# A change to a kernel

A Trainium2 kernel in raw Bass for eight cores. Each change is traced through the code before it is run; then its result is given, and at the end why.

## The inputs

From the reference program:

~~~python
kernel_name = 'mk_seq_postln_d1_jaxref_1024_ab2f21'
~~~

The reference program's inputs, by name, type and shape, before any split over the cores:

~~~text
L0_attn_x: float32 [4, 4096, 1024]
L0_attn_wq: float32 [1024, 1024]
L0_attn_wk: float32 [1024, 1024]
L0_attn_wv: float32 [1024, 1024]
L0_attn_wgq: float32 [1024, 512]
L0_attn_wgk: float32 [1024, 512]
L0_attn_wgv: float32 [1024, 512]
L0_attn_r_out_w: float32 [512, 1024]
L0_attn_gate_local_w: float32 [16, 64]
L0_attn_gate_remote_w: float32 [16, 64]
L0_attn_w_out: float32 [1024, 1024]
L0_ffn_router_w: float32 [8, 1024]
L0_ffn_router_b: float32 [8]
L0_ffn_lang_w: float32 [4, 1024]
L0_ffn_lang_b: float32 [4]
L0_ffn_w1: float32 [8, 1024, 4096]
L0_ffn_b1: float32 [8, 4096]
L0_ffn_w2: float32 [8, 4096, 1024]
L0_ffn_b2: float32 [8, 1024]
~~~

## The kernel

This version passes the check below. Parts that the changes do not touch are left out, as marked.

~~~python
from contextlib import ExitStack
import numpy as np
import ml_dtypes
import concourse.bass as bass
import concourse.mybir as mybir
from concourse.bass_utils import run_bass_kernel_spmd
F32 = mybir.dt.float32
BF16 = mybir.dt.bfloat16
I32 = mybir.dt.int32
AF = mybir.ActivationFunctionType
ALU = mybir.AluOpType
AX = mybir.AxisListType.X
BF16NP = ml_dtypes.bfloat16
D = 1024
# ... lines 15 to 51 left out
def build_program():
# ... lines 53 to 92 left out
    with es:
# ... lines 94 to 103 left out
        PS = es.enter_context(nc.psum_tensor("ps", [128, 4096], F32))
        PB = [PS[:, 512 * i:512 * i + 512] for i in range(8)]
# ... lines 106 to 115 left out
        wo_t = sba("wo_t", [128, 8192], BF16)
# ... lines 117 to 124 left out
        x1bb = sba("x1bb", [128, D], BF16)
# ... lines 126 to 128 left out
        id_f = sba("id_f", [128, 128], F32)
# ... lines 130 to 136 left out
        ln_s = sba("ln_s", [128, 8], F32)
# ... lines 138 to 165 left out
        x1_tc = [x1_t0, x1_t1]
# ... lines 167 to 171 left out
        combT = sba("combT", [128, D], BF16)
# ... lines 173 to 275 left out
        t_wo = sem("t_wo")
        t_x1t = sem("t_x1t")
        t_rt = sem("t_rt")
# ... lines 279 to 290 left out
        s_x1 = sem("s_x1")
        s_x1b = sem("s_x1b")
        s_x1t = sem("s_x1t")
# ... lines 294 to 318 left out
        v_x1t = sem("v_x1t")
        v_lg = sem("v_lg")
        v_rl = sem("v_rl")
        v_oh = sem("v_oh")
        v_pos = sem("v_pos")
# ... lines 324 to 336 left out
        def tensor_program(t):
            t.wait_ge(d_id, 32)
            def x_transposes(k, n):
# ... lines 340 to 345 left out
                for dc in range(8):
                    ins = t.transpose(bank[:, :].bitcast(BF16)[:, dc * 128:(dc + 1) * 128],
                                      xb[n % XR][:, dc * 128:(dc + 1) * 128], id_b[:, :])
                ins.then_inc(t_xt, 1)
            def pooled(i):
                j = i - 2
                t.wait_ge(d_xb[i % XR], 16 * (i // XR + 1))
                for nh in range(2):
                    ins = t.matmul(PB[6 + nh][0:64, :], poolw[:, 62 - 2 * j:126 - 2 * j],
                                   xb[i % XR][:, nh * 512:(nh + 1) * 512], start=(j == 0), stop=(j == 31))
# ... lines 356 to 360 left out
            def keys(G, first, mc, lo, n):
                bank = proj_bank(G, first)
                for kc in range(8):
                    ins = t.matmul(bank[:, 0:n], W0[:, kc * 1024 + mc * 128:kc * 1024 + mc * 128 + 128],
                                   xT[:, kc * 1280 + lo:kc * 1280 + lo + n], start=(kc == 0), stop=(kc == 7))
                ins.then_inc(t_p, 1)
            def queries(G, first, dc, lo):
                bank = proj_bank(G, first)
                for kc in range(8):
                    ins = t.matmul(bank[:, :], W1[:, kc * 1024 + dc * 128:kc * 1024 + dc * 128 + 128],
                                   xT[:, kc * 1280 + lo:kc * 1280 + lo + 512], start=(kc == 0), stop=(kc == 7))
                ins.then_inc(t_p, 1)
            def vals(G, first, pos, nh):
                bank = proj_bank(G, first)
                for kc in range(8):
                    ins = t.matmul(bank[:, :], xT[:, kc * 1280 + pos * 128:kc * 1280 + pos * 128 + 128],
                                   W0[:, kc * 1024 + nh * 512:kc * 1024 + nh * 512 + 512],
                                   start=(kc == 0), stop=(kc == 7))
                ins.then_inc(t_p, 1)
            def gates():
                for tt in range(8):
                    for kc in range(8):
                        ins = t.matmul(PB[4][:, tt * 32:(tt + 1) * 32],
                                       QT[:, kc * 1024 + tt * 128:kc * 1024 + tt * 128 + 128],
                                       Wg[:, kc * 32:(kc + 1) * 32], start=(kc == 0), stop=(kc == 7))
                ins.then_inc(t_gate, 1)
            def lat_queries(m, p, lo):
                for kc in range(8):
                    ins = t.matmul(PB[p][:, :], W1[:, kc * 512 + p * 128:kc * 512 + p * 128 + 128],
                                   xT[:, kc * 1280 + lo:kc * 1280 + lo + 512], start=(kc == 0), stop=(kc == 7))
# ... lines 391 to 393 left out
                t.wait_ge(s_gq, z + 1)
                if z >= 2:
                    t.wait_ge(s_le, z - 1)
                t.matmul(PB[4 + p % 2][:, :], GKbd[:, p * 128:(p + 1) * 128], GQT[:, p * 512:(p + 1) * 512],
                         start=True, stop=True).then_inc(t_ls, 1)
            def lat_values(m, p):
                z = 4 * m + p
                t.wait_ge(v_lm, z + 1)
                if z >= 1:
                    t.wait_ge(v_lat, z)
                t.matmul(PB[6][:, :], onesbd[:, :], eP[z % 2][:, :], start=True, stop=True)
                t.matmul(PB[7][:, :], GVbd[:, p * 128:(p + 1) * 128], eP[z % 2][:, :],
                         start=True, stop=True).then_inc(t_ll, 1)
            def lat_out(m, i):
                tc = 4 * m + i
                if i >= 2:
                    t.wait_ge(v_rem, tc - 1)
                for nh in range(2):
                    for p in range(4):
                        ins = t.matmul(PB[2 * (i % 2) + nh][:, :],
                                       latT[:, p * 512 + i * 128:p * 512 + i * 128 + 128],
                                       ro_t[:, p * 1024 + nh * 512:p * 1024 + nh * 512 + 512],
                                       start=(p == 0), stop=(p == 3))
                ins.then_inc(t_rem, 1)
            def latent(b):
                for n in range(2):
                    m = 2 * b + n
                    lo = 512 * n + (256 if b == 0 else 0)
                    if n == 1:
                        t.wait_ge(v_rem, 4 * m)
                    lat_queries(m, 0, lo)
                    lat_queries(m, 1, lo)
                    lat_scores(m, 0)
                    lat_queries(m, 2, lo)
                    lat_scores(m, 1)
                    lat_values(m, 0)
                    lat_queries(m, 3, lo)
                    lat_scores(m, 2)
                    lat_values(m, 1)
                    lat_scores(m, 3)
                    lat_values(m, 2)
                    lat_values(m, 3)
                    t.wait_ge(v_lat, 4 * m + 4)
                    for i in range(4):
                        lat_out(m, i)
            def scores(tc, h):
                u = 16 * tc + h
                if u >= 3:
                    t.wait_ge(s_ex, u - 2)
                po = 64 * (h % 2)
                for c in range(3):
                    pos = ring(tc - 2 + c)
                    ins = t.matmul(PB[u % 3][:, c * 128:(c + 1) * 128],
                                   KT[po:po + 64, (h // 2) * 1280 + pos * 128:(h // 2) * 1280 + pos * 128 + 128],
                                   QT[po:po + 64, (h // 2) * 1024 + (tc % 8) * 128:
                                      (h // 2) * 1024 + (tc % 8) * 128 + 128], start=True, stop=True)
                ins.then_inc(t_st, 1)
            def values(tc, h):
                u = 16 * tc + h
                g = 0 if h < 6 else (1 if h < 11 else 2)
                first = PVG[g][0]
                gp = 3 * tc + g
                t.wait_ge(v_mk, u + 1)
                if h == first and gp >= 2:
                    t.wait_ge(v_pvg, gp - 1)
                for c in range(3):
                    pos = ring(tc - 2 + c)
                    ins = t.matmul(PB[3 + gp % 2][:, (h - first) * 65:(h - first) * 65 + 65],
                                   Pt[u % 4][:, c * 128:(c + 1) * 128],
                                   V[:, pos * 1040 + h * 65:pos * 1040 + h * 65 + 65],
                                   start=(c == 0), stop=(c == 2))
                ins.then_inc(t_pv, 1)
            def heads_transposed(tc):
                t.wait_ge(v_pvg, 3 * tc + 3)
                if tc >= 1:
                    t.wait_ge(v_x1t, tc)
                bank = PB[5][:, :].bitcast(BF16)
                for dc in range(8):
                    ins = t.transpose(bank[:, dc * 128:(dc + 1) * 128],
# ... lines 473 to 512 stand in the diff
                t.matmul(PB[7][:, 64:96], tri[:, 128:256], cumx[:, :], start=False,
                         stop=True).then_inc(t_pos, 1)
            def local(b):
                t.wait_ge(v_rem, 8 * b + 8)
# ... lines 517 to 532 stand in the diff
                values(8 * b + 7, 15)
            for i in range(10):
                x_transposes(i, i)
                if i >= 2:
                    pooled(i)
            G = 0
            t.wait_ge(v_xt, 10)
            t.wait_ge(d_wk, 16)
            def other_tokens(G):
                if G % 2 == 0 and G < 48:
                    pooled(10 + G // 2)
            for lo, n in ((0, 512), (512, 512), (1024, 256)):
                for mc in range(8):
                    keys(G, 0, mc, lo, n)
                    other_tokens(G)
                    G += 1
            t.wait_ge(d_wq, 16)
            for n in range(2):
                for dc in range(8):
                    queries(G, 0, dc, 256 + 512 * n)
                    other_tokens(G)
                    G += 1
            t.wait_ge(d_wv, 16)
            for pos in range(10):
                for nh in range(2):
                    vals(G, 0, pos, nh)
                    other_tokens(G)
                    G += 1
            t.wait_ge(d_wg, 16)
            t.wait_ge(v_p, NP0)
            gates()
            t.wait_ge(v_xp, 1)
            bank = PB[5][:, :].bitcast(BF16)
            for dc in range(8):
                ins = t.transpose(bank[:, dc * 64:(dc + 1) * 64], xpb[0:64, dc * 128:(dc + 1) * 128],
                                  id_b[0:64, 0:64])
            ins.then_inc(t_xp, 1)
            t.wait_ge(v_xpT, 1)
            t.wait_ge(d_wgk, 16)
            for gc in range(4):
                for kc in range(8):
                    ins = t.matmul(PB[6][:, gc * 128:(gc + 1) * 128],
                                   wgk_t[:, kc * 512 + gc * 128:kc * 512 + gc * 128 + 128],
                                   xpT2[:, kc * 128:(kc + 1) * 128], start=(kc == 0), stop=(kc == 7))
            ins.then_inc(t_gk, 1)
            t.wait_ge(d_wgv, 16)
            for kc in range(8):
                ins = t.matmul(PB[7][:, :], xpT2[:, kc * 128:(kc + 1) * 128],
                               wgv_t[:, kc * 512:(kc + 1) * 512], start=(kc == 0), stop=(kc == 7))
            ins.then_inc(t_gv, 1)
            t.wait_ge(d_wgq, 16)
            t.wait_ge(d_const, 16 * 9)
            t.wait_ge(v_gk, 1)
            t.wait_ge(v_gv, 1)
            t.wait_ge(s_gate, 1)
            t.wait_ge(d_ro, 16)
            latent(0)
            local(0)
            t.wait_ge(s_ex, 128)
            t.wait_ge(v_pvg, 24)
            for k in range(10, 18):
                x_transposes(k, k + 24)
            t.wait_ge(v_xt, 18)
            t.wait_ge(d_wk2, 16)
            def last_tiles(k):
                if k == 0:
                    x1_transposed(6)
                elif k == 1:
                    heads_transposed(7)
                elif k == 2:
                    router(6)
                elif k == 4:
                    out_proj(7)
                elif k == 11:
                    x1_transposed(7)
                elif k == 13:
                    router(7)
            for n in range(2):
                for mc in range(8):
# ... lines 612 to 615 left out
            for n in range(2):
                for dc in range(8):
                    queries(G, NP0, dc, 512 * n)
                    G += 1
            t.wait_ge(d_wv2, 16)
            for pos in range(8):
                for nh in range(2):
                    vals(G, NP0, pos, nh)
# ... lines 624 to 628 left out
            t.wait_ge(v_lg, 8)
            latent(1)
            local(1)
            x1_transposed(14)
            heads_transposed(15)
            router(14)
            out_proj(15)
            x1_transposed(15)
            router(15)
            positions(3)
            t.wait_ge(v_pos, 4)
            t.matmul(PB[7][:, 96:104], tri[:, 128:256], cumb[:, :], start=True,
                     stop=True).then_inc(t_cnt, 1)
            def transposed_tokens(s):
                for u in range(NSUB):
# ... lines 644 to 649 left out
                    for kc in range(8):
                        ins = t.transpose(bank[:, kc * 128:(kc + 1) * 128],
                                          xg[k][:, kc * 128:(kc + 1) * 128], id_b[:, :])
                    ins.then_inc(t_xT, 1)
            transposed_tokens(0)
            for g in range(NE):
                for j in range(SG):
                    s = g * SG + j
                    t.wait_ge(v_xT, NSUB * (s + 1))
                    for c in range(4):
# ... lines 660 to 662 left out
                        for q in (2 * c, 2 * c + 1):
                            if 8 * s + q >= 4:
                                t.wait_ge(s_gelu, 8 * s + q - 3)
                            for fq in range(4):
                                f8 = 4 * (q % 2) + fq
                                for kc in range(8):
                                    ins = t.matmul(PB[q % 4][:, fq * 128:(fq + 1) * 128],
                                                   w1A[:, c * 8192 + (f8 * 8 + kc) * 128:
                                                       c * 8192 + (f8 * 8 + kc) * 128 + 128],
                                                   xTs[s % 2][:, kc * BT:(kc + 1) * BT],
                                                   start=(kc == 0), stop=(kc == 7))
# ... lines 674 to 676 left out
                for j in range(SG):
                    s = g * SG + j
                    t.wait_ge(s_gelu, 8 * (s + 1))
                    for u in range(NSUB):
# ... lines 681 to 687 left out
                        for c in range(4):
# ... lines 689 to 692 left out
                            for f8 in range(8):
                                f = 8 * c + f8
                                for nh in range(2):
                                    ins = t.matmul(PB[bank + nh][:, :],
                                                   hT[j][:, f * BT + u * 128: f * BT + u * 128 + 128],
                                                   w2B[:, c * 8192 + f8 * 1024 + nh * 512:
                                                       c * 8192 + f8 * 1024 + nh * 512 + 512],
# ... lines 700 to 704 left out
        def vector_program(v):
# ... lines 706 to 724 left out
            def query_copy(G, dc, n):
                v.wait_ge(t_p, G + 1)
                v.tensor_copy(QT[:, dc * 1024 + n * 512:dc * 1024 + (n + 1) * 512],
                              PB[G % 4][:, :]).then_inc(v_p, 1)
            def value_copy(G, pos, nh):
                v.wait_ge(t_p, G + 1)
                v.tensor_copy(V[:, pos * 1040 + nh * 520:pos * 1040 + nh * 520 + 520]
# ... lines 732 to 811 left out
            def heads_copy(tc):
                v.wait_ge(t_ct, tc + 1)
                v.tensor_copy(combT[:, :], PB[5][:, :].bitcast(BF16)).then_inc(v_ct, 1)
            def residual(tc):
                v.wait_ge(t_wo, tc + 1)
                v.wait_ge(d_xre[tc % 2], 16 * (tc // 2 + 1))
                v.scalar_tensor_tensor(x1_tc[tc % 2][:, :], x1_tc[tc % 2][:, :], 1.0, PS[:, 3072:4096],
                                       ALU.mult, ALU.add, accum_out=ln_s[:, 0:1]).then_inc(v_sum, 1)
                v.wait_ge(v_sum, tc + 1)
                v.tensor_scalar(ln_s[:, 1:2], ln_s[:, 0:1], -1.0 / 1024, None, ALU.mult).then_inc(v_nm1, 1)
            def shift(tc):
                v.wait_ge(s_rsd, tc + 1)
                v.wait_ge(v_nm1, tc + 1)
                v.tensor_tensor(ln_s[:, 5:6], ln_s[:, 1:2], ln_s[:, 4:5], ALU.mult).then_inc(v_nmr1, 1)
            def x1_copy(tc):
                v.wait_ge(t_x1t, 2 * tc + 1)
                v.tensor_copy(x1Tf[:, 0:512], PB[5][:, :]).then_inc(v_x1t, 1)
            def logits(tc):
                v.wait_ge(t_rt, tc + 1)
                v.tensor_tensor(lg[:, (tc % 4) * 12:(tc % 4) * 12 + 12], PB[7][:, 0:12], lrb[:, :],
                                ALU.add).then_inc(v_lg, 1)
# ... lines 833 to 848 left out
                own += 1
                v.wait_ge(v_own, own)
                v.tensor_tensor(e8(rl)[:, :, 0:4], lp3[:, :, 0:4], lp3[:, :, 1:5], ALU.add)
                v.tensor_tensor(e8(rl)[:, :, 4:8], lp3[:, :, 0:4], lp3[:, :, 1:5], ALU.add).then_inc(v_own, 1)
                own += 1
                v.wait_ge(v_own, own)
                v.scalar_tensor_tensor(e8(rl), e8(rl), 0.1, lg3[:, :, 4:12], ALU.mult, ALU.add).then_inc(v_rl, 1)
                return own
            def best(own, dst, mx, src):
                v.reduce_max(mx[:, :], e8(src), axis=AX).then_inc(v_own, 1)
                own += 1
                v.wait_ge(v_own, own)
                v.tensor_tensor(e8(key), e8(src), over(mx[:, :], 8), ALU.is_ge).then_inc(v_own, 1)
                own += 1
                v.wait_ge(v_own, own)
                v.tensor_tensor(e8(key), e8(key), w8, ALU.mult).then_inc(v_own, 1)
                own += 1
                v.wait_ge(v_own, own)
                v.reduce_max(s4[:, :], e8(key), axis=AX).then_inc(v_own, 1)
                own += 1
                v.wait_ge(v_own, own)
                v.tensor_tensor(e8(dst), e8(key), over(s4[:, :], 8), ALU.is_ge).then_inc(v_own, 1)
                own += 1
                v.wait_ge(v_own, own)
                return own
            def choices(own, b):
                v.wait_ge(s_e8, b + 1)
                v.reduce_sum(s4[:, :], e8(p8), axis=AX).then_inc(v_own, 1)
                own += 1
                v.wait_ge(v_own, own)
                v.reciprocal(r4[:, :], s4[:, :]).then_inc(v_own, 1)
                own += 1
                v.wait_ge(v_own, own)
                v.tensor_tensor(e8(p8), e8(p8), over(r4[:, :], 8), ALU.mult).then_inc(v_own, 1)
                own += 1
                v.wait_ge(v_own, own)
                own = best(own, oh1, m1, p8)
                v.scalar_tensor_tensor(rl[:, :], oh1[:, :], -2.0, p8[:, :], ALU.mult, ALU.add).then_inc(v_own, 1)
                own += 1
                v.wait_ge(v_own, own)
                own = best(own, oh2, m2, rl)
                v.tensor_tensor(ohb[:, :], oh1[:, :], oh2[:, :], ALU.add)
                v.tensor_copy(cumx[:, 0:8], cumb[:, :])
                v.tensor_tensor(s4[:, :], m1[:, :], m2[:, :], ALU.add).then_inc(v_own, 1)
                own += 1
                v.wait_ge(v_own, own)
                v.reciprocal(r4[:, :], s4[:, :]).then_inc(v_own, 1)
                own += 1
                for k in range(3):
                    v.wait_ge(v_own, own)
                    v.tensor_tensor(cumx[:, 8 * k + 8:8 * k + 16], cumx[:, 8 * k:8 * k + 8],
                                    ohb[:, 8 * k:8 * k + 8], ALU.add).then_inc(v_own, 1)
                    own += 1
                v.wait_ge(v_own, own)
                v.tensor_tensor(cumb[:, :], cumx[:, 24:32], ohb[:, 24:32], ALU.add).then_inc(v_oh, 1)
                pw3 = pw[:, 8 * b:8 * b + 8].rearrange("p (t k) -> p t k", k=2)
                v.tensor_tensor(pw3[:, :, 0], m1[:, :], r4[:, :], ALU.mult)
                v.tensor_tensor(pw3[:, :, 1], m2[:, :], r4[:, :], ALU.mult).then_inc(v_own, 1)
                own += 1
                v.wait_ge(v_own, own)
                return own
            def places(own, b):
                v.wait_ge(t_pos, b + 1)
                v.tensor_tensor(e8(posx), PB[7][:, 64:96].rearrange("p (t c) -> p t c", c=8),
                                cst[:, C_E2048:C_E2048 + 8].unsqueeze(1).to_broadcast((128, 4, 8)),
                                ALU.add).then_inc(v_pos, 1)
                v.wait_ge(v_pos, b + 1)
                vv3 = vv[:, 8 * b:8 * b + 8].rearrange("p (t k) -> p t k", k=2)
                v.tensor_tensor(key[:, :], posx[:, :], oh1[:, :], ALU.mult)
                v.tensor_tensor(rl[:, :], posx[:, :], oh2[:, :], ALU.mult).then_inc(v_own, 1)
                own += 1
                v.wait_ge(v_own, own)
                v.reduce_sum(vv3[:, :, 0], e8(key), axis=AX)
                v.reduce_sum(vv3[:, :, 1], e8(rl), axis=AX).then_inc(v_own, 1)
                own += 1
                v.wait_ge(v_own, own)
                v.tensor_copy(vi[:, 8 * b:8 * b + 8], vv[:, 8 * b:8 * b + 8]).then_inc(v_vi, 1)
                return own
            def local(own, b):
# ... lines 928 to 946 stand in the diff
                    if h == 7:
                        own = heads(own, tc, 0)
                    elif h == 12:
                        own = heads(own, tc, 1)
                    elif h == 1 and tc % 8 >= 1:
                        own = heads(own, tc - 1, 2)
                return heads(own, 8 * b + 7, 2)
            for k in range(10):
                x_copy(k)
            G = 0
            for lo, n in ((0, 512), (512, 512), (1024, 256)):
                for mc in range(8):
                    key_copy(G, mc, lo, n)
                    G += 1
            for n in range(2):
                for dc in range(8):
                    query_copy(G, dc, n)
                    G += 1
            for pos in range(10):
                for nh in range(2):
                    value_copy(G, pos, nh)
                    G += 1
            v.wait_ge(d_const, 16 * 9)
            v.wait_ge(t_pool, 32)
            v.tensor_copy(xpb[0:64, :], PS[0:64, 3072:4096]).then_inc(v_xp, 1)
            own = gate_values(own, 0)
            v.wait_ge(t_xp, 1)
            xp3 = PB[5][:, :].bitcast(BF16)[:, 0:512].rearrange("p (k c) -> p k c", c=64)
            xpT3 = xpT2[:, :].rearrange("p (k c) -> p k c", c=128)
            v.tensor_copy(xpT3[:, :, 0:64], xp3)
            v.tensor_copy(xpT3[:, :, 64:128], xp3).then_inc(v_xpT, 1)
            for bank, dst, done, out in ((PB[6], GKbd, t_gk, v_gk), (PB[7], GVbd, t_gv, v_gv)):
                v.wait_ge(done, 1)
                for r in (0, 64):
                    ins = v.tensor_copy(dst[r:r + 64, :].rearrange("p (g c) -> p g c", c=128)[:, :, r:r + 64],
                                        bank[r:r + 64, :].rearrange("p (g c) -> p g c", c=128)[:, :, r:r + 64])
                ins.then_inc(out, 1)
            own = latent(own, 0)
            own = local(own, 0)
            for k in range(10, 18):
                x_copy(k)
            for n in range(2):
                for mc in range(8):
                    key_copy(G, mc, 512 * n, 512)
                    k = G - NP0
                    G += 1
                    if k == 1:
                        x1_copy(6)
                    elif k == 2:
                        heads_copy(7)
                    elif k == 3:
                        logits(6)
                    elif k == 6:
                        residual(7)
                    elif k == 8:
                        shift(7)
                    elif k == 12:
                        x1_copy(7)
                    elif k == 14:
                        logits(7)
            for n in range(2):
                for dc in range(8):
                    query_copy(G, dc, n)
                    G += 1
            for pos in range(8):
                for nh in range(2):
                    value_copy(G, pos, nh)
                    G += 1
            own = gate_values(own, 1)
            own = latent(own, 1)
            own = local(own, 1)
            x1_copy(14)
            heads_copy(15)
            logits(14)
            residual(15)
            shift(15)
            x1_copy(15)
            logits(15)
            own = languages(own, 3)
            own = choices(own, 3)
            own = places(own, 3)
# ... lines 1028 to 1276 left out
                v.wait_ge(v_own, own)
                v.scalar_tensor_tensor(ce8, r8, float(CAP) - 0.5, ce8, ALU.is_ge, ALU.mult).then_inc(v_own, 1)
                own += 1
                v.wait_ge(v_own, own)
                v.tensor_tensor(yi[:, lo:lo + 8], v8, ce8, ALU.add).then_inc(v_yi, 1)
                v.wait_ge(v_yi, lo // 8 + 1)
                return own
            v.tensor_scalar(frb[:, :], fr[:, :], float(BT), None, ALU.mult).then_inc(v_own, 1)
            own += 1
            for g in range(NE):
                for j in range(SG):
                    s = g * SG + j
                    v.wait_ge(d_b1, 16 * SG * (g + 1))
                    for q in range(8):
                        v.wait_ge(t_h, 8 * s + q + 1)
                        v.tensor_tensor(PB[q % 4][:, :].rearrange("p (f c) -> p f c", c=BT),
                                        PB[q % 4][:, :].rearrange("p (f c) -> p f c", c=BT),
                                        b1s[j][:, 4 * q:4 * q + 4].unsqueeze(2).to_broadcast((128, 4, BT)),
                                        ALU.add).then_inc(v_hb, 1)
                        if q == 3 and j + 1 < SG:
                            token_copy(s + 1)
                for k in range(NUNIT):
                    i = g * NUNIT + k
                    s = g * SG + k // NSUB
                    if k == NUNIT - 1 and g + 1 < NE:
                        token_copy(s + 1)
                    v.wait_ge(t_s2, 4 * i + 4)
                    v.wait_ge(d_b2, 16 * (s + 1))
                    if i >= 2:
                        v.wait_ge(d_y[i % 2], 16 * (i // 2))
                    for nh in range(2):
                        v.tensor_tensor(yst[i % 2][:, nh * 512:(nh + 1) * 512], PB[4 + 2 * (k % 2) + nh][:, :],
                                        b2s[:, nh * 512:(nh + 1) * 512], ALU.add).then_inc(v_y, 1)
                    if g == 0 and k < 4:
                        own = answer_rows(own, 8 * k)
            for i in range(NT):
                xr = w1A[:, :].bitcast(F32)[:, i * 1024:(i + 1) * 1024]
                g1 = w2B[:, :].bitcast(F32)[:, (i % 8) * 2048:(i % 8) * 2048 + 1024]
                g2 = w2B[:, :].bitcast(F32)[:, (i % 8) * 2048 + 1024:(i % 8) * 2048 + 2048]
                o = 8 * (i % 4)
                v.wait_ge(d_xr, 64)
                v.wait_ge(d_g[i % 8], 32 * (i // 8 + 1))
                v.scalar_tensor_tensor(xr, g1, pw[:, 2 * i:2 * i + 1], xr, ALU.mult, ALU.add).then_inc(v_own, 1)
                own += 1
                v.wait_ge(v_own, own)
                v.scalar_tensor_tensor(xr, g2, pw[:, 2 * i + 1:2 * i + 2], xr, ALU.mult, ALU.add,
                                       accum_out=st2[:, o:o + 1]).then_inc(v_t, 1)
                v.wait_ge(v_t, i + 1)
                v.tensor_scalar(st2[:, o + 1:o + 2], st2[:, o:o + 1], -1.0 / 1024, None, ALU.mult).then_inc(v_nm, 1)
                v.wait_ge(s_rsd2, i + 1)
                v.wait_ge(v_nm, i + 1)
                v.tensor_tensor(st2[:, o + 5:o + 6], st2[:, o + 1:o + 2], st2[:, o + 4:o + 5],
                                ALU.mult).then_inc(v_nmr, 1)
        def scalar_program(s):
            s.wait_ge(v_init, 7)
            def gate_exp(b):
                s.wait_ge(t_gate, b + 1)
                if b >= 1:
                    s.wait_ge(v_gate, b)
                s.activation(gexp[:, :], PB[4][:, 0:256], AF.Exp, scale=-1.0).then_inc(s_gate, 1)
            def lat_query_copy(m, p):
                z = 4 * m + p
                s.wait_ge(t_gq, z + 1)
                if z >= 4:
                    s.wait_ge(t_ls, z - 3)
                s.activation(GQT[:, p * 512:(p + 1) * 512], PB[p][:, :], AF.Identity).then_inc(s_gq, 1)
            def lat_exp(m, p):
                z = 4 * m + p
                s.wait_ge(t_ls, z + 1)
                if z >= 2:
                    s.wait_ge(t_ll, z - 1)
                s.activation(eP[z % 2][:, :], PB[4 + p % 2][:, :], AF.Exp, scale=0.125).then_inc(s_le, 1)
            def latent(b):
                for m in (2 * b, 2 * b + 1):
                    lat_query_copy(m, 0)
                    lat_query_copy(m, 1)
                    lat_exp(m, 0)
                    lat_query_copy(m, 2)
                    lat_exp(m, 1)
# ... lines 1356 to 1377 stand in the diff
            def lang_exp(b):
                s.wait_ge(v_lg, 4 * b + 4)
                s.activation(lp[:, :].rearrange("p (t c) -> p t c", c=5)[:, :, 0:4],
                             lg[:, :].rearrange("p (t c) -> p t c", c=12)[:, :, 0:4], AF.Exp).then_inc(s_e4, 1)
            def router_exp(b):
                s.wait_ge(v_rl, b + 1)
                s.activation(p8[:, :], rl[:, :], AF.Exp).then_inc(s_e8, 1)
            def local(b):
                for u in range(128 * b, 128 * b + 128):
                    tc, h = u // 16, u % 16
                    s.wait_ge(t_st, u + 1)
# ... lines 1389 to 1417 stand in the diff
            for sl in range(NSLOT):
                j = sl % SG
                if sl >= SG:
                    s.wait_ge(t_s2, 4 * NSUB * (sl - SG + 1))
                for q in range(8):
                    s.wait_ge(v_hb, 8 * sl + q + 1)
                    s.activation(hT[j][:, q * 4 * BT:(q + 1) * 4 * BT], PB[q % 4][:, :],
                                 AF.Gelu).then_inc(s_gelu, 1)
            for i in range(NT):
                xr = w1A[:, :].bitcast(F32)[:, i * 1024:(i + 1) * 1024]
                o = 8 * (i % 4)
                s.wait_ge(v_nm, i + 1)
                s.activation(hT[0][:, 0:1024], xr, AF.Square, bias=st2[:, o + 1:o + 2],
                             accum_out=st2[:, o + 2:o + 3]).then_inc(s_sq2, 1)
                s.wait_ge(s_sq2, i + 1)
                s.activation(st2[:, o + 3:o + 4], st2[:, o + 2:o + 3], AF.Ln, scale=1.0 / 1024,
                             bias=eps_c[:, :]).then_inc(s_ln2, 1)
                s.wait_ge(s_ln2, i + 1)
                s.activation(st2[:, o + 4:o + 5], st2[:, o + 3:o + 4], AF.Exp, scale=-0.5).then_inc(s_rsd2, 1)
                s.wait_ge(v_nmr, i + 1)
                s.activation(xr, xr, AF.Identity, scale=st2[:, o + 4:o + 5],
                             bias=st2[:, o + 5:o + 6]).then_inc(s_out, 1)
        def gpsimd_program(g):
            bc_list = g.to_reg(NE * 2048 - 1)
            bc_tok = g.to_reg(2047)
            bc_b1 = g.to_reg(NE * 128 - 1)
            bc_b2 = g.to_reg(NE - 1)
            bc_w = g.to_reg(NE * 512 - 1)
            bc_p = [g.to_reg(max(gr, 1) * 512 - 1) for gr in range(NE)]
            bc_wf = g.to_reg(NE * 2048 - 1)
            bc_y = g.to_reg(NSLOT * BT - 1)
            def x_load(n):
                i = n if n < 34 else n - 24
                if n in (8, 9):
                    g.wait_ge(t_xt, n - 7)
                elif n >= 10:
                    g.wait_ge(t_pool, n - 9)
                g.dma_start(xb[n % XR][:, :], x_comb[i, :, :]).then_inc(d_xb[n % XR], 16)
            def cast(i):
                e, c, k = i // 16, (i // 4) % 4, i % 4
                r = (4 * e + c) * 128
                if i >= 2:
                    g.wait_ge(d_cast[i % 2], 16 * (i // 2))
                g.dma_start(w1s[r:r + 128, :].rearrange("p (a b) -> (p a) b", b=2048)[128 * k:128 * k + 128, :],
                            w1_in[e, c, :, :].rearrange("p (a b) -> (p a) b", b=2048)[128 * k:128 * k + 128, :]
                            ).then_inc(d_cast[i % 2], 16)
            for n in range(4):
                x_load(n)
            g.dma_start(W0[:, :], wk_in).then_inc(d_wk, 16)
            for n in range(4, 10):
                x_load(n)
            g.dma_start(W1[:, :], wq_in).then_inc(d_wq, 16)
            g.dma_start(Wg[:, :], wg_in).then_inc(d_wg, 16)
            for n in range(10, 18):
                x_load(n)
            g.dma_start(wgk_t[:, :], wgk_in).then_inc(d_wgk, 16)
            g.dma_start(wgv_t[:, :], wgv_in).then_inc(d_wgv, 16)
            g.dma_start(ro_t[:, :], ro_in).then_inc(d_ro, 16)
            for n in range(18, 30):
                x_load(n)
            g.wait_ge(t_p, 24)
            g.wait_ge(d_wks, 16)
            g.dma_start(W0[:, :], wv_in).then_inc(d_wv, 16)
            for n in range(30, 34):
                x_load(n)
            g.wait_ge(t_p, 40)
            g.wait_ge(d_wqs, 16)
            g.dma_start(W1[:, 0:4096], wgq_in).then_inc(d_wgq, 16)
            g.dma_start(wo_t[:, :], wo_in).then_inc(d_wo, 16)
            for n in range(34, 42):
                x_load(n)
            def scatter(b, i):
                g.wait_ge(v_vi, b + 1)
                for n in range(8 * b, 8 * b + 8):
                    if n >= 1:
                        g.wait_ge(d_ids, 16 * n)
                    g.indirect_dma_start(idtab, bass.IndirectOffsetOnAxis(ap=vi[:, n:n + 1], axis=0),
                                         tokid[:, (n // 2) * 16:(n // 2) * 16 + 16], None,
                                         bounds_check=bc_list, oob_is_err=False).then_inc(d_ids, 16)
# ... lines 1497 to 1619 left out
        def sync_program(y):
            y.dma_start(id_b[:, :], identb_in).then_inc(d_id, 16)
            y.dma_start(poolw[:, :], poolw_in).then_inc(d_id, 16)
            y.dma_start(id_f[:, :], ident_in).then_inc(d_const, 16)
# ... lines 1624 to 1634 left out
            y.dma_start(x1_tc[0][:, :], x_comb[2, :, :]).then_inc(d_xre[0], 16)
# ... lines 1636 to 1648 left out
            y.dma_start(x1_tc[1][:, :], x_comb[3, :, :]).then_inc(d_xre[1], 16)
# ... lines 1650 to 1653 left out
            for tc in range(NT):
# ... lines 1655 to 1659 left out
                y.wait_ge(s_x1, tc + 1)
                y.dma_start(x1s[tc, :, :], x1_tc[tc % 2][:, :]).then_inc(d_x1, 16)
                y.wait_ge(s_x1b, tc + 1)
                y.dma_start(x1b[tc * 128:(tc + 1) * 128, :], x1bb[:, :]).then_inc(d_x1b, 16)
                if tc + 2 < NT:
                    y.wait_ge(t_x1t, 2 * tc + 2)
                    y.wait_ge(d_x1, 16 * (tc + 1))
                    y.dma_start(x1_tc[tc % 2][:, :], x_comb[4 + tc, :, :]).then_inc(d_xre[tc % 2], 16)
# ... lines 1668 to 1718 left out
def _build_mask(half):
# ... lines 1720 to 1722 left out
    if half == 0:
# ... lines 1724 to 1727 left out
def _build_latmask(half):
    n_rel = np.arange(128)[:, None] % 64
    s_glob = half * 2048 + np.arange(2048)[None, :]
    n_g = np.where(n_rel < 32, half * 32 + n_rel, (1 - half) * 32 + (n_rel - 32))
    return (n_g <= s_glob // 64).astype(BF16NP)
def kernel(L0_attn_x, L0_attn_wq, L0_attn_wk, L0_attn_wv, L0_attn_wgq, L0_attn_wgk,
# ... lines 1734 to 1782 left out
    for c in range(8):
        b, half = c // 2, c % 2
        own = x[b, half * 2048:(half + 1) * 2048]
        halo = (x[b, 2048 - 256:2048] if half == 1 else np.zeros((256, D), np.float32))
        other = x[b, (1 - half) * 2048:(2 - half) * 2048]
# ... lines 1788 to 1791 left out
        m["latmask"] = latmasks[half]
        m["mask"] = masks[half]
# ... lines 1794 to 1797 left out
    for c in range(8):
        b, half = c // 2, c % 2
        out[b, half * 2048:(half + 1) * 2048] = res.results[c]["out"]
    return out
~~~

## The check

Each version is built for the chip and then run in the instruction-level simulator with its race detector on. The run must end, and the outputs must be finite and agree with the reference within bounds. A version can fail by a data race, a semaphore race, a deadlock, NaN or inf, wrong values, a read of memory that it has not written, or a refusal by the build. The simulator fills memory that was never written with NaN and refuses most reads of bytes that still belong to an earlier tile.

## Change 1, to the kernel above

~~~diff
--- before.py
+++ after.py
@@ -473,40 +473,53 @@
                                       comb[:, (tc % 8) * 1024 + dc * 128:(tc % 8) * 1024 + dc * 128 + 128],
                                       id_b[:, :])
                 ins.then_inc(t_ct, 1)
-            def out_proj(tc):
+            def out_ready(tc):
                 t.wait_ge(v_ct, tc + 1)
                 if tc == 0:
                     t.wait_ge(d_wo, 16)
                 if tc >= 1:
                     t.wait_ge(s_x1t, tc)
                     t.wait_ge(v_nm1, tc)
-                    if tc >= 2:
-                        t.wait_ge(v_lg, tc if tc % 8 == 7 else tc - 1)
-                for nh in range(2):
-                    for kc in range(8):
-                        ins = t.matmul(PB[6 + nh][:, :], combT[:, kc * 128:(kc + 1) * 128],
-                                       wo_t[:, kc * 1024 + nh * 512:kc * 1024 + nh * 512 + 512],
-                                       start=(kc == 0), stop=(kc == 7))
-                ins.then_inc(t_wo, 1)
-            def x1_transposed(tc):
+                    t.wait_ge(v_lg, tc)
+            def out_proj(tc):
+                out_ready(tc)
+                for k in range(4):
+                    out_quarter(k)
+            def out_quarter(k):
+                nh = k // 2
+                for kc in range(4 * (k % 2), 4 * (k % 2) + 4):
+                    ins = t.matmul(PB[6 + nh][:, :], combT[:, kc * 128:(kc + 1) * 128],
+                                   wo_t[:, kc * 1024 + nh * 512:kc * 1024 + nh * 512 + 512],
+                                   start=(kc == 0), stop=(kc == 7))
+                if k == 3:
+                    ins.then_inc(t_wo, 1)
+            def x1_half(tc, half):
                 t.wait_ge(s_x1, tc + 1)
                 t.wait_ge(v_ct, tc + 1)
                 t.wait_ge(v_nm1, tc + 1)
-                for half in range(2):
-                    for d4 in range(4):
-                        dc = 4 * half + d4
-                        ins = t.transpose(PB[5 + half][:, d4 * 128:(d4 + 1) * 128],
-                                          x1_tc[tc % 2][:, dc * 128:(dc + 1) * 128], id_f[:, :])
-                    ins.then_inc(t_x1t, 1)
-            def router(tc):
-                t.wait_ge(v_x1t, tc + 1)
-                t.wait_ge(s_x1t, tc + 1)
-                if tc in (4, 8, 12):
-                    t.wait_ge(v_pos, tc // 4)
-                for kc in range(8):
+                for d4 in range(4):
+                    dc = 4 * half + d4
+                    ins = t.transpose(PB[5 + half][:, d4 * 128:(d4 + 1) * 128],
+                                      x1_tc[tc % 2][:, dc * 128:(dc + 1) * 128], id_f[:, :])
+                ins.then_inc(t_x1t, 1)
+            def x1_transposed(tc):
+                x1_half(tc, 0)
+                x1_half(tc, 1)
+            def router_half(tc, half):
+                if half == 0:
+                    t.wait_ge(v_x1t, tc + 1)
+                    if tc in (4, 8, 12):
+                        t.wait_ge(v_pos, tc // 4)
+                else:
+                    t.wait_ge(s_x1t, tc + 1)
+                for kc in range(4 * half, 4 * half + 4):
                     ins = t.matmul(PB[7][:, 0:12], x1Tf[:, kc * 128:(kc + 1) * 128],
                                    lrw[:, kc * 12:(kc + 1) * 12], start=(kc == 0), stop=(kc == 7))
-                ins.then_inc(t_rt, 1)
+                if half == 1:
+                    ins.then_inc(t_rt, 1)
+            def router(tc):
+                router_half(tc, 0)
+                router_half(tc, 1)
             def positions(b):
                 t.wait_ge(v_oh, b + 1)
                 t.matmul(PB[7][:, 64:96], tri[:, 0:128], ohb[:, :], start=True, stop=False)
@@ -517,16 +530,18 @@
                 for u in range(128 * b, 128 * b + 128):
                     tc, h = u // 16, u % 16
                     scores(tc, h)
-                    if h == 0 and tc % 8 >= 2:
-                        x1_transposed(tc - 2)
-                    if h == 1 and tc in (6, 10, 14):
+                    if h in (1, 2) and tc % 8 >= 2:
+                        x1_half(tc - 2, h - 1)
+                    if h == 0 and tc in (6, 10, 14):
                         positions((tc - 6) // 4)
-                    if h == 3 and tc % 8 >= 2:
-                        router(tc - 2)
-                    if h == 4 and tc % 8 >= 1:
+                    if h in (4, 5) and tc % 8 >= 2:
+                        router_half(tc - 2, h - 4)
+                    if h == 3 and tc % 8 >= 1:
                         heads_transposed(tc - 1)
-                    if h == 7 and tc % 8 >= 1:
-                        out_proj(tc - 1)
+                    if 7 <= h <= 10 and tc % 8 >= 1:
+                        if h == 7:
+                            out_ready(tc - 1)
+                        out_quarter(h - 7)
                     if u >= 128 * b + 2:
                         values((u - 2) // 16, (u - 2) % 16)
                 values(8 * b + 7, 14)
@@ -928,19 +943,19 @@
                 for u in range(128 * b, 128 * b + 128):
                     tc, h = u // 16, u % 16
                     mask(tc, h)
-                    if h == 1 and tc % 8 >= 2:
+                    if h == 1 and tc in (6, 10, 14):
+                        own = places(own, (tc - 6) // 4)
+                    if h == 2 and tc % 8 >= 2:
                         x1_copy(tc - 2)
-                    if h == 2 and tc in (6, 10, 14):
-                        own = places(own, (tc - 6) // 4)
-                    if h == 4 and tc % 8 >= 2:
+                    if h == 6 and tc % 8 >= 2:
                         logits(tc - 2)
-                    if h == 5 and tc % 8 >= 1:
+                    if h == 4 and tc % 8 >= 1:
                         heads_copy(tc - 1)
-                    if h == 9 and tc % 8 >= 1:
+                    if h == 11 and tc % 8 >= 1:
                         residual(tc - 1)
                     if h == 10 and tc in (5, 9, 13):
                         own = languages(own, (tc - 5) // 4)
-                    if h == 12 and tc % 8 >= 1:
+                    if h == 14 and tc % 8 >= 1:
                         shift(tc - 1)
                     if h == 14 and tc in (5, 9, 13):
                         own = choices(own, (tc - 5) // 4)
@@ -1356,22 +1371,24 @@
                     lat_query_copy(m, 3)
                     lat_exp(m, 2)
                     lat_exp(m, 3)
-            def norm(tc):
+            def squares(tc):
                 s.wait_ge(v_nm1, tc + 1)
                 s.activation(combT[:, :], x1_tc[tc % 2][:, :], AF.Square, bias=ln_s[:, 1:2],
                              accum_out=ln_s[:, 2:3]).then_inc(s_sq, 1)
+            def deviation(tc):
                 s.wait_ge(s_sq, tc + 1)
                 s.activation(ln_s[:, 3:4], ln_s[:, 2:3], AF.Ln, scale=1.0 / 1024, bias=eps_c[:, :]).then_inc(s_ln, 1)
                 s.wait_ge(s_ln, tc + 1)
                 s.activation(ln_s[:, 4:5], ln_s[:, 3:4], AF.Exp, scale=-0.5).then_inc(s_rsd, 1)
             def normed(tc):
                 s.wait_ge(v_nmr1, tc + 1)
+                s.activation(x1_tc[tc % 2][:, :], x1_tc[tc % 2][:, :], AF.Identity, scale=ln_s[:, 4:5],
+                             bias=ln_s[:, 5:6]).then_inc(s_x1, 1)
+            def bf16_rows(tc):
+                s.wait_ge(s_x1, tc + 1)
                 if tc >= 1:
                     s.wait_ge(d_x1b, 16 * tc)
-                s.activation(x1bb[:, :], x1_tc[tc % 2][:, :], AF.Identity, scale=ln_s[:, 4:5],
-                             bias=ln_s[:, 5:6]).then_inc(s_x1b, 1)
-                s.activation(x1_tc[tc % 2][:, :], x1_tc[tc % 2][:, :], AF.Identity, scale=ln_s[:, 4:5],
-                             bias=ln_s[:, 5:6]).then_inc(s_x1, 1)
+                s.activation(x1bb[:, :], x1_tc[tc % 2][:, :], AF.Identity).then_inc(s_x1b, 1)
             def x1_copy(tc):
                 s.wait_ge(t_x1t, 2 * tc + 2)
                 s.activation(x1Tf[:, 512:1024], PB[6][:, :], AF.Identity).then_inc(s_x1t, 1)
@@ -1389,29 +1406,39 @@
                     if u >= 4:
                         s.wait_ge(t_pv, u - 3)
                     s.activation(Pt[u % 4][:, :], PB[u % 3][:, 0:384], AF.Exp, scale=0.125).then_inc(s_ex, 1)
-                    if h == 1 and tc % 8 >= 2:
+                    if h == 0 and tc % 8 >= 2:
+                        bf16_rows(tc - 2)
+                    if h == 3 and tc % 8 >= 2:
                         x1_copy(tc - 2)
-                    if h == 8 and tc in (5, 9, 13):
+                    if h == 9 and tc in (5, 9, 13):
                         lang_exp((tc - 5) // 4)
-                    if h == 10 and tc % 8 >= 1:
-                        norm(tc - 1)
-                    if h == 12 and tc in (5, 9, 13):
+                    if h == 11 and tc in (5, 9, 13):
                         router_exp((tc - 5) // 4)
+                    if h == 12 and tc % 8 >= 1:
+                        squares(tc - 1)
                     if h == 13 and tc % 8 >= 1:
+                        deviation(tc - 1)
+                    if h == 15 and tc % 8 >= 1:
                         normed(tc - 1)
             gate_exp(0)
             latent(0)
             local(0)
+            bf16_rows(6)
             x1_copy(6)
-            norm(7)
+            squares(7)
+            deviation(7)
             normed(7)
+            bf16_rows(7)
             x1_copy(7)
             gate_exp(1)
             latent(1)
             local(1)
+            bf16_rows(14)
             x1_copy(14)
-            norm(15)
+            squares(15)
+            deviation(15)
             normed(15)
+            bf16_rows(15)
             x1_copy(15)
             lang_exp(3)
             router_exp(3)
~~~

### Trace

1. Hunks in order.
   - Tensor helpers: `out_proj` becomes `out_ready` plus four `out_quarter(k)` (PB6, PB7, `combT`), and its wait on `v_lg` becomes `tc` for every `tc >= 1`. `x1_transposed` splits into `x1_half` (PB5, PB6). `router` splits into `router_half` (PB7[0:12], `x1Tf`).
   - Tensor `local`: `positions` at h 0, x1 halves at 1 and 2, `heads_transposed` at 3, router halves at 4 and 5, out quarters at 7 to 10.
   - Vector `local`: `places` at 1, `x1_copy` at 2, `heads_copy` at 4, `logits` at 6, `residual` at 11, `shift` at 14.
   - Scalar helpers: `norm` splits into `squares` and `deviation`; `normed` keeps only the fp32 write; `bf16_rows` makes `x1bb` from `x1_tc`.
   - Scalar `local` and tails: new places for these calls.

2. Accumulation groups cut in pieces. Quarters 0 and 1 run kc 0..3 and 4..7 in PB6, and quarters 2 and 3 do the same in PB7. `start=(kc == 0)` occurs once per bank. Between the pieces PE issues `scores` (PB0-2) and `values` (PB3-4). The Trainium skill's PSUM page says a first matmul clears the written bits of its whole bank, so a start in PB6 or PB7 between pieces would be fatal. Router halves lie at h 4 and 5 and are complete before h 7, `positions` lies at h 0, and x1 half 1 (PB6) at h 2. None falls inside a group. Between router halves only PB0-4 are written. `t_wo` and `t_rt` still rise once per tile.

3. PB5, tile tc=3. `x1_half(1,0)` waits `v_ct` 2, so `heads_copy(1)` has read the bank. Vector's `x1_copy(1)` at h 2 waits `t_x1t` 3, the half-0 increment. `heads_transposed(2)` at h 3 waits `v_x1t` 2, which is that copy. `heads_copy(2)` at h 4 waits `t_ct` 3. Every handover has its wait.

4. PB6 and PB7, tc=3. Half 1 at h 2 overwrites what `residual(1)` read, and `v_nm1` 2 covers this, since vector waits `v_sum` before raising it. Scalar's `x1_copy(1)` at h 3 waits `t_x1t` 4. `out_ready(2)` waits `s_x1t` 2, `v_nm1` 2 and `v_lg` 2; the last is `logits(1)` at vector h 6, reading PB7[0:12]. The out projection therefore cannot touch either bank early. `router_half(1,0)` follows `out_ready(1)`, which waited `v_lg` 1, and the x1 halves, which waited `v_nm1` 2. At tc=1 `out_ready(0)` needs no logits. At tc=9 `out_ready(8)` wants `v_lg` 8, delivered by `logits(7)` at k=14 of the projections.

5. `positions(0)` one head earlier, at tc=6, h 0: could it meet `residual(4)` still reading PB7? It waits `v_oh` 1, raised in `choices` at vector (5,14), after `residual(4)` at (5,11) and its `v_sum` wait. `places` at (6,1) waits `t_pos` 1. `router_half(4,0)` waits `v_pos` 1 before writing the bank. `own` passes from `places` into `heads` in the same iteration, so its counting stays consistent. tc=10 and 14 repeat this with 2 and 3.

6. `x1Tf` and half waits. Half 0 reads kc 0..3, columns 0:512, written by vector under `v_x1t`; half 1 reads 512:1024, written by scalar under `s_x1t`. Each half waits for its own writer. Overwriting for the next tile follows `t_x1t`, raised by PE transposes after the previous router matmuls; the skill's TensorE page says matmuls complete in program order.

7. `combT`. `heads_copy(tc-1)` must come after `squares(tc-2)` wrote its junk there. The chain is `s_sq`, `deviation`, `s_rsd`, `shift`, `v_nmr1`, `normed`, `s_x1`, x1 half, `v_x1t`, `heads_transposed`, `t_ct`. `squares(tc-1)` waits `v_nm1`, which follows `t_wo` after all four quarters. Closed.

8. `bf16_rows`, the new read. It reads `x1_tc[tc % 2]`, normalised in place by `normed`, and has `s.wait_ge(s_x1, tc + 1)`, so the same-engine read after write is guarded. Could the sync load of tile tc+2 overwrite the buffer first? The queue executes `y.wait_ge(s_x1b, tc + 1)` before that load, and `s_x1b` now marks the end of this read. The `x1s` DMA reading alongside is read against read; `d_x1` is waited before the reload. `x1bb` reuse is guarded by `d_x1b` at 16*tc. The value is the fp32 result rounded to bf16, as before.

9. `ln_s`. `residual(tc)` writes columns 0 and 1 after `shift(tc-1)`, which waited `s_rsd`, hence after `squares` read column 1. `deviation(tc)` writes column 4 after scalar waited `s_x1` for `normed(tc-1)` in `bf16_rows(tc-1)`, and after `v_nmr1` for the vector read. `shift(tc)` writes column 5 after `s_rsd`, which lies behind that same `s_x1` wait. Closed.

10. Cycles, tile tc=5. Step 10 of PE raises `t_wo`; vector `residual(4)` follows mask 11; scalar `squares(4)` stands after exp 12; `deviation` after exp 13; vector `shift` after mask 14; `normed` after exp 15. Each waits on something at an equal or earlier head. PE step 14 needs only exp 11 and mask 12, and step 15 needs exp 12 and mask 13. Exp 15 needs values(11), issued at PE step 13.
    `logits(3)` at vector 6 follows router half 1 at PE 5; `lang_exp` at scalar 9 needs that `v_lg` 4; `languages` at vector 10; `router_exp` at scalar 11; `choices` at vector 14. Forward all the way.

11. Cycles across the tile edge. PE at (6,0) waits `v_oh` from vector (5,14), which needs exp 14 and `s_e8` only. PE at (6,1) waits `s_x1` 5 from scalar (5,15), and only then issues values(5,15). Vector's `heads(5,2)` at (6,1) awaits those values, and PE h 3 awaits `v_pvg` 18 and `v_x1t` 5 from vector h 1 and 2. Exp(6,3) needs values(5,15), from PE step 1. No step waits on a later one.

12. Tails. After `local(0)` scalar runs `bf16_rows(6)`, `x1_copy(6)`, `squares(7)`, `deviation(7)`, `normed(7)`, `bf16_rows(7)`, `x1_copy(7)`. PE has `x1_transposed(6)` at k=0, `out_proj(7)` at 4, `x1_transposed(7)` at 11, and vector `residual(7)` at 6, `shift(7)` at 8. `out_ready(7)` wants `v_lg` 7, from `logits(6)` at k=3. The bank of `x_transposes` is left out, but it follows `s_ex` 128 and `v_pvg` 24, which come after `residual(6)` and all PB5 and PB6 copies of that block. Second tail: `bf16_rows(14)` through `x1_copy(15)` in the same order.

13. Operands: `bf16_rows` is an SBUF-to-SBUF Identity with a bf16 output, the form the old code used; no buffer grows. Every new helper is defined under the called name, and no printed call of `norm` remains.

14. Weighing: no fault found. The riskiest access is the `bf16_rows` read of a buffer that is reloaded, closed by `y.wait_ge(s_x1b, tc + 1)`; next is the split PB7 group, closed by `t.wait_ge(v_lg, tc)`. What remains is the omitted sync lines, which the change does not touch. The forecast is a pass.

Verdict before the run: it passes the check (chance of passing: 90 in 100).

### Result

The version passed the check. It also gave the right result on a Trainium2 chip.

## Why change 1 passed

A near version failed with a data race:

~~~text
PsumBankConflict: PSUM bank conflict (core 0): PE WRITE(ps) and the earlier DVE READ(ps) both use PSUM bank 7, partitions 0-31, and nothing orders them: the earlier instruction is DVE instruction #188 and engine PE is only synchronized with DVE instructions through #187.
Prior Instruction I-19373 : DVE TensorTensor out=[dt.float32@lg_set:[[48, 128], [1, 12]]] in=[dt.float32@ps_set+3584:[[4096, 128], [1, 12]], dt.float32@lrb_s_set:[[12, 128], [1, 12]]] op=AluOpType.add  update:S[v_lg]++1
[cut]
~~~

From that version to this one:

~~~diff
--- before.py
+++ after.py
@@ -481,6 +481,5 @@
                     t.wait_ge(s_x1t, tc)
                     t.wait_ge(v_nm1, tc)
-                    if tc >= 2:
-                        t.wait_ge(v_lg, tc if tc % 8 == 7 else tc - 1)
+                    t.wait_ge(v_lg, tc)
             def out_proj(tc):
                 out_ready(tc)
~~~

The place that could most easily have broken is PSUM bank 7. `logits(tc)` reads `PB[7][:, 0:12]` on the Vector engine, and the next output projection writes `PB[6 + nh]`, whose nh 1 half is the same bank.

The change moves that read later, from h 4 to h 6, just before the projection at h 7. In the old order the wait on `v_lg` inside a block was `tc - 1` from tile 2 on, and there was none at tile 1. That was enough because `heads_copy(tc)` at h 5 came after the read at h 4 on the Vector engine, so the projection's wait on `v_ct` covered the read. Now `heads_copy` stands at h 4, ahead of the read at h 6, and `v_ct` no longer covers it. At `out_ready(tc)` the newest router result is that of tile tc-1, and its read is the tc-th increment of `v_lg`, so the wait has to be for tc. The line `t.wait_ge(v_lg, tc)` does that.

The near version kept `tc if tc % 8 == 7 else tc - 1`. Its message names this pair: a DVE TensorTensor reading 12 columns at `ps_set+3584`, which is 7 × 512, and raising `v_lg`, against a PE write in bank 7, with PE synchronised only through the DVE instruction before it. In the vector loop `mask` of head 6 stands just before the read, and `values` waits for it by `v_mk`; no wait covered the read itself. The kept `v_lg` wait was one count short, and at tile 1, under `if tc >= 2:`, it was absent; the printed part of the message does not say which tile it caught.

The rule comes from the Trainium skill's PSUM page: two engines on one bank and quadrant must be ordered, whatever the columns. The message applies it.

The trace in hindsight. The forecast was right, by the right cause: step 4 decided it, with `v_lg` 2 before `out_proj(2)`, and step 14 ranked that line second. One word is false. Step 11 says that vector (5,14) "needs exp 14 and s_e8 only"; `shift(4)` stands before `choices` at that head and waits for `s_rsd` 5 as well. That count comes from scalar (5,13), an earlier head, so no cycle arises and the conclusion stands. Step 12 rested partly on the left-out bank of `x_transposes`; the result settles that doubt, and the chip run gave right values.

To carry over. When a PSUM read is moved to just before the matmuls that reuse its bank, recount the semaphore value the writer waits for, since a wait one increment short still names the right semaphore.
